# A change to a kernel

A Trainium2 kernel in Tile. Each change is traced through the code before it is run; then its result is given, and at the end why.

## The inputs

From the reference program:

~~~python
kernel_name = 'mk_cond_seq_d4_seqx_r4_1508e6'
~~~

The reference program's inputs, by name, type and shape:

~~~text
x: float32 [32, 256, 256]
cond_2048: float32 [32, 512]
cond_1024: float32 [32, 256]
mask_BxS_ik0: int32 [32, 256]
mask_BxS_ff1: float32 [32, 256]
mask_BxSx1_fk1: float32 [32, 256, 1]
L0_cond_norm_scale: float32 [256]
L0_cond_norm_bias: float32 [256]
L0_cond_Wq: float32 [256, 256]
L0_cond_bq: float32 [256]
L0_cond_Wk: float32 [256, 256]
L0_cond_bk: float32 [256]
L0_cond_Wv: float32 [256, 256]
L0_cond_bv: float32 [256]
L0_cond_film_emb_W: float32 [512, 512]
L0_cond_film_emb_b: float32 [512]
L0_cond_film_norm_scale: float32 [256]
L0_cond_film_norm_bias: float32 [256]
L0_cond_film_out_W: float32 [256, 256]
L0_cond_film_out_b: float32 [256]
L1_cond_norm_w: float32 [256]
L1_cond_norm_b: float32 [256]
L1_cond_q_w: float32 [256, 256]
L1_cond_q_b: float32 [256]
L1_cond_k_w: float32 [256, 256]
L1_cond_k_b: float32 [256]
L1_cond_v_w: float32 [256, 256]
L1_cond_v_b: float32 [256]
L1_cond_emb_w: float32 [512, 512]
L1_cond_emb_b: float32 [512]
L1_cond_sb_norm_w: float32 [256]
L1_cond_sb_norm_b: float32 [256]
L1_cond_out_w: float32 [256, 256]
L1_cond_out_b: float32 [256]
L2_cond_norm1_g: float32 [256]
L2_cond_norm1_b: float32 [256]
L2_cond_norm2_g: float32 [256]
L2_cond_norm2_b: float32 [256]
L2_cond_Wx: float32 [512, 256]
L2_cond_bx: float32 [512]
L2_cond_Wz: float32 [512, 256]
L2_cond_bz: float32 [512]
L2_cond_Wf: float32 [256, 512]
L2_cond_bf: float32 [256]
L2_cond_Wada: float32 [768, 512]
L2_cond_bada: float32 [768]
L2_cond_Wc1: float32 [512, 512]
L2_cond_bc1: float32 [512]
L2_cond_Wc2: float32 [512, 512]
L2_cond_bc2: float32 [512]
L2_cond_Wdbc1: float32 [96, 512]
L2_cond_Wdt1: float32 [512, 64]
L2_cond_bdt1: float32 [512]
L2_cond_Alog1: float32 [512, 16]
L2_cond_Dp1: float32 [512]
L2_cond_Wdbc2: float32 [96, 512]
L2_cond_Wdt2: float32 [512, 64]
L2_cond_bdt2: float32 [512]
L2_cond_Alog2: float32 [512, 16]
L2_cond_Dp2: float32 [512]
L3_cond_ln_w: float32 [256]
L3_cond_ln_b: float32 [256]
L3_cond_Wq: float32 [256, 256]
L3_cond_bq: float32 [256]
L3_cond_Wk: float32 [256, 256]
L3_cond_bk: float32 [256]
L3_cond_Wv: float32 [256, 256]
L3_cond_bv: float32 [256]
L3_cond_W_emb: float32 [512, 512]
L3_cond_b_emb: float32 [512]
L3_cond_ln2_w: float32 [256]
L3_cond_ln2_b: float32 [256]
L3_cond_W_out: float32 [256, 256]
L3_cond_b_out: float32 [256]
~~~

## The kernel

This version passes the check below. Parts that the changes do not touch are left out, as marked.

~~~python
from contextlib import ExitStack
import concourse.bass as bass
import concourse.tile as tile
from concourse import mybir
from concourse.masks import make_identity
from concourse._compat import with_exitstack
F32 = mybir.dt.float32
I32 = mybir.dt.int32
AF = mybir.ActivationFunctionType
ALU = mybir.AluOpType
AX = mybir.AxisListType
# ... lines 12 to 19 stand in the diff
    ("ng2", 2), ("nb2", 2), ("bx", 4), ("bz", 4), ("bc1", 4), ("bc2", 4),
    ("bdt1", 4), ("bdt2", 4), ("dp1", 4), ("dp2", 4),
    ("ng3", 2), ("nb3", 2), ("fg3", 2), ("fb3", 2), ("fe3", 4),
]
_COL = {}
for _n, _w in _COLS:
# ... lines 26 to 43 stand in the diff
    nc.gpsimd.memset(nhalf, -0.5)
    def load(name, shape, src, eng=None, pool=None, **kw):
# ... lines 46 to 56 stand in the diff
    for i, name in enumerate(("bo0", "bo1", "bf", "bo3")):
        r, j = divmod(_ROWS.index(name), 3)
        nc.scalar.dma_start(out=brow[32 * i : 32 * i + 1], in_=a["rows"][r : r + 1, j])
    def bias_row(i):
        at = slice(32 * i, 32 * i + 1)
        return brow[at], ones[at]
    def wtile(name, k, m):
        return const.tile([P, k, m], F32, name="w_" + name)
    def wsrc(name):
        return a[name].rearrange("(k p) m -> p k m", p=P)
    wo = [const.tile([P, 2, 256], F32, name=f"wo{i}") for i in range(3)]
    wfo = wtile("wf", 4, 256)
    blocks = load("blocks", [P, 2, P], a["blocks"])
    w0 = {n: wtile(n + "0", 2, 256) for n in ("wk", "wv", "wq")}
    w3 = {n: wtile(n + "3", 2, 256) for n in ("wk", "wv", "wq")}
    w1 = {"wq": wtile("wq1", 2, 512), "wk": wtile("wk1", 2, 512), "wv": wtile("wv1", 2, 256)}
    wx = wtile("wx", 2, 512)
    wcz = [wtile(f"wcz{d}", 2, 512) for d in range(2)]
    wdm = [wtile(f"wdm{d}", 2, R + 1 + N) for d in range(2)]
    wbt = [wtile(f"wbt{d}", 2, N) for d in range(2)]
    wdp = wtile("wdp", 2, 512)
    wdt = const.tile([R + 1, 2, 512], F32, name="wdt")
    aneg = [const.tile([P, 4, N], F32, name=f"alog{i}") for i in (1, 2)]
    mm = const.tile([2 * B, 3, D], F32, name="mm")
    mod, mb = mm[B : 2 * B], mm[0:B]
# ... lines 82 to 89 stand in the diff
        wraw = {}
        for n in ("wk0", "wv0", "wq0"):
            wraw[n] = load("r" + n, [P, 2, 256], wsrc(n), pool=pre)
        for n, m in (("wq1", 512), ("wk1", 512), ("wv1", 256)):
            wraw[n] = load("r" + n, [P, 2, m], wsrc(n), nc.scalar, pre)
        def col(name, i=None):
            o, w = _COL[name]
            return cols[:, o : o + w] if i is None else cols[:, o + i : o + i + 1]
        cond = load("cond", [B, 512], a["cond"], pool=pre)
        m0i = load("m0i", [B, S], a["mask0"], nc.scalar, pre, dtype=I32)
        m1 = load("m1", [B, S], a["mask1"], nc.scalar, pre)
        m3 = load("m3", [B, S], a["mask3"], nc.scalar, pre)
        wf = {}
        for l in (0, 1, 3):
            wf[l] = load(f"fw{l}", [P, 4, 512], a[f"film{l}"].rearrange("(k p) m -> p k m", p=P), pool=pre, tag="fw", bufs=1)
        for i, n in enumerate(("wo0", "wo1", "wo3")):
            nc.scalar.dma_start(out=wo[i], in_=wsrc(n))
        wraw["wz"] = load("rwz", [P, 2, 512], wsrc("wz"), nc.scalar, pre)
        wc = [load(f"rwc{i}", [P, 4, 512], wsrc(f"wc{i}"), nc.scalar, pre, tag="rwc", bufs=1) for i in (1, 2)]
        wdbc = [load(f"rwdbc{i}", [P, 4, 96], wsrc(f"wdbc{i}"), nc.scalar, pre) for i in (1, 2)]
        for i in (1, 2):
            nc.scalar.dma_start(out=wdt[0:R, i - 1, :], in_=a[f"wdt{i}"])
            nc.scalar.dma_start(out=aneg[i - 1], in_=a[f"alog{i}"].rearrange("(c p) n -> p c n", p=P))
        wraw["wx"] = load("rwx", [P, 2, 512], wsrc("wx"), nc.scalar, pre)
        for n in ("wk3", "wv3", "wq3"):
            wraw[n] = load("r" + n, [P, 2, 256], wsrc(n), nc.scalar, pre)
        nc.scalar.dma_start(out=wfo, in_=wsrc("wf"))
        wada = load("wada", [P, 4, 768], a["wada"].rearrange("(k p) m -> p k m", p=P), nc.sync, pre)
        bada = load("bada", [1, 768], a["bada"], nc.sync, pre)
        g1 = load("g1", [B, D], a["n1g"].to_broadcast([B, D]), nc.sync, pre)
        b1 = load("b1", [B, D], a["n1b"].to_broadcast([B, D]), nc.sync, pre)
        at1 = pre.tile([1, 256], F32, name="at1")
        nc.gpsimd.memset(at1, 0.0)
        nc.gpsimd.memset(at1[:, 255:256], 1.0)
        last = pre.tile([P, P], F32, name="last")
        nc.gpsimd.memset(last, 0.0)
        nc.gpsimd.memset(last[:, P - 1 : P], 1.0)
        at64 = pre.tile([P, R + 1], F32, name="at64")
        nc.gpsimd.memset(at64, 0.0)
        nc.gpsimd.memset(at64[:, R : R + 1], 1.0)
        def fold_of(l):
            f = pre.tile([P, 2, 256], F32, tag="fold", name=f"fold{l}", bufs=2)
            v = pre.tile([P, 1], F32, tag="foldv", name="foldv", bufs=2)
            nc.gpsimd.memset(f, 0.0)
            for k in range(2):
                nc.vector.tensor_scalar(f[:, k, k * P : (k + 1) * P], ident, col(f"ng{l}", k), None, ALU.mult)
            nc.vector.scalar_tensor_tensor(v, ident[:, P - 1 : P], -1.0, col(f"ng{l}", 1), ALU.mult, ALU.mult)
            nc.vector.tensor_scalar(f[:, 1, 0:255], f[:, 1, 0:255], v, None, ALU.add)
# ... lines 138 to 140 left out
        def diag_cols(name):
            t = pre.tile([P, 4, P], F32, tag="dcol", name="dcol", bufs=2)
            nc.vector.tensor_tensor(
                t, ident.unsqueeze(1).to_broadcast([P, 4, P]), col(name).unsqueeze(2).to_broadcast([P, 4, P]), ALU.mult
            )
            return t
        def fold(f, w, m, dst, brow_=None, bcol=None):
            for c in range(2):
                ps = bank()[:, :m]
# ... lines 150 to 154 left out
                if biased and bcol is None:
# ... lines 156 to 161 left out
                nc.any.tensor_copy(dst[:, c, :], ps)
        f = fold_of(0)
        for n in ("wk", "wv", "wq"):
# ... lines 165 to 170 left out
        ps = bank()
# ... lines 172 to 175 left out
        for l in (0, 1, 3):
            ps = bank()
            pv = ps[:, :128].rearrange("p (c b) -> p c b", b=B)
# ... lines 179 to 204 left out
        ps = bank()
        for i in range(3):
            for c in range(2):
                o = (2 * i + c) * B
                nc.tensor.transpose(ps[:, o : o + B], mv_[:, i, c * P : (c + 1) * P], ident[:B, :B])
        nc.vector.tensor_copy(valid.rearrange("p i c b -> p (i c b)"), ps[:, : 6 * B])
        f = fold_of(1)
        fold(f, wraw["wq1"], 512, w1["wq"], bcol="qb1")
        fold(f, wraw["wk1"], 512, w1["wk"], bcol="kb1")
        fold(f, wraw["wv1"], 256, w1["wv"], brow_="bv1")
        ada = pre.tile([B, 768], F32, name="ada")
        for lo, n in ((0, 512), (512, 256)):
            ps = bank()
            for k in range(4):
                nc.tensor.matmul(ps[:B, :n], scT[:, k, :], wada[:, k, lo : lo + n], start=k == 0, stop=False)
            nc.tensor.matmul(ps[:B, :n], ones[0:1, :B], bada[0:1, lo : lo + n], start=False, stop=True)
            nc.vector.tensor_copy(ada[:, lo : lo + n], ps[:B, :n])
        nc.vector.tensor_scalar(ada[:, 256:512], ada[:, 256:512], 1.0, None, ALU.add)
        nc.vector.tensor_tensor(mod[:, 0, :], ada[:, 256:512], g1, ALU.mult)
        nc.vector.tensor_tensor(mod[:, 1, :], ada[:, 256:512], b1, ALU.mult)
        nc.vector.tensor_tensor(mod[:, 1, :], mod[:, 1, :], ada[:, 0:256], ALU.add)
        nc.vector.tensor_copy(mod[:, 2, :], ada[:, 512:768])
        f = fold_of(2)
        wzt = pre.tile([P, 4, 256], F32, name="wzt")
        for e in range(4):
            ps = bank()[:, :256]
# ... lines 231 to 234 left out
            nc.any.tensor_copy(wzt[:, e, :], ps)
        bz = wzt[:, :, 255:256].rearrange("p e o -> p (e o)")
        nc.vector.tensor_tensor(bz, bz, col("bz"), ALU.add)
        dpt = pre.tile([P, 4, 256], F32, name="dpt")
        for d in range(2):
            wct = pre.tile([P, 4, 256], F32, tag="wct", name="wct")
            for e in range(4):
                ps = bank()[:, :256]
# ... lines 243 to 246 left out
                nc.any.tensor_copy(wct[:, e, :], ps)
            bcz = wct[:, :, 255:256].rearrange("p e o -> p (e o)")
            nc.vector.tensor_tensor(bcz, bcz, col(f"bc{d + 1}"), ALU.add)
            for e in range(4):
                if d == 0:
                    nc.vector.tensor_scalar(dpt[:, e, :], wct[:, e, :], col("dp1", e), None, ALU.mult)
                else:
                    nc.vector.scalar_tensor_tensor(
                        dpt[:, e, :], wct[:, e, :], col("dp2", e), dpt[:, e, :], ALU.mult, ALU.add
                    )
            for src_, dst in ((wct, wcz[d]),) if d == 0 else ((wct, wcz[d]), (dpt, wdp)):
                for c in range(2):
                    ps = bank()
                    for e in range(4):
                        nc.tensor.transpose(ps[:, e * P : (e + 1) * P], src_[:, e, c * P : (c + 1) * P], ident)
                    nc.any.tensor_copy(dst[:, c, :], ps)
            for c in range(2):
                ps = bank()[:, :96]
# ... lines 265 to 268 left out
                nc.vector.tensor_copy(wdm[d][:, c, 0:R], ps[:, 0:R])
                nc.vector.tensor_copy(wbt[d][:, c, :], ps[:, R : R + N])
                nc.vector.tensor_copy(wdm[d][:, c, R + 1 :], ps[:, R + N :])
            nc.vector.memset(wdm[d][:, 0, R : R + 1], 0.0)
            nc.vector.tensor_copy(wdm[d][:, 1, R : R + 1], ident[:, P - 1 : P])
            ps = bank()
            nc.tensor.matmul(
                ps[: R + 1], at64, diag_cols(f"bdt{d + 1}").rearrange("p c q -> p (c q)"), start=True, stop=True
            )
            nc.vector.tensor_copy(wdt[R : R + 1, d, :], ps[R : R + 1])
        fold(f, wraw["wx"], 512, wx, bcol="bx")
        nc.vector.tensor_scalar(wfo, wfo, 0.5, None, ALU.mult)
        for t in aneg:
            nc.scalar.activation(t, t, AF.Exp)
            nc.vector.tensor_scalar(t, t, -1.0, None, ALU.mult)
        f = fold_of(3)
# ... lines 285 to 323 stand in the diff
        ps = bank()
# ... lines 325 to 340 stand in the diff
        yield
        return xT
    def tok_proj(xT, w, bias=None, nk=2):
        ps = bank()
# ... lines 345 to 355 stand in the diff
        yn = work(ch, 0)
        normed(yn, y, nm, rs)
        yield
        ps = turn(yn)
# ... lines 360 to 375 stand in the diff
        dh = D // heads
        hc = heads // 2
        kp = bank()
# ... lines 379 to 420 stand in the diff
        qT = copy_of(turn(qe), work(ch, 4))
        yield
        ap = bank()
        lhs, rhs = (kS, vS) if k_first else (vS, kS)
# ... lines 425 to 460 stand in the diff
        yield
# ... lines 462 to 469 stand in the diff
                for j in range(2):
# ... lines 471 to 513 stand in the diff
        for g2 in range(2):
            av = None
            for h8 in range(8):
                h = 8 * g2 + h8
                g, j = divmod(h, 4)
# ... lines 519 to 534 stand in the diff
                yield
            yT = copy_of(av, work(ch, 2))
            yield
# ... lines 538 to 546 stand in the diff
            yield
# ... lines 548 to 659 stand in the diff
        diags[b, d, k] = t
    def scan(b, d):
# ... lines 662 to 738 stand in the diff
        yield from act_of(b)
        if b + 1 < B:
            yield from front(b + 1)
    for _ in front(0):
        pass
    for b in range(B):
        chains = [(back(b - 1), 1)] if b > 0 else []
        chains.append((ahead(b), 2))
        for d in range(2):
            if d == 1:
                while 1 not in state[b] or "act" not in state[b]:
                    next(chains[-1][0])
            for _ in scan(b, d):
                for chain, units in chains:
                    for _ in range(units):
                        next(chain, None)
        for chain, _ in chains:
            for _ in chain:
# ... lines 757 to 762 stand in the diff
    z = {k: np.asarray(v) for k, v in i.items()}
    def heads(w):
        w = w.reshape(-1, 16, 16)
        return np.concatenate([w, np.zeros(w.shape, f)], -1)
    def head_cols(v, one):
        v = heads(v)
        v[:, :, one] = 1.0
        return v.reshape(512)
# ... lines 771 to 787 left out
    at = np.arange(128)
    pat = np.zeros((B, 128), f)
    pat[:, 16::32] = 1.0
    o = {
        "x": z["x"], "cond": z["cond_2048"],
        "mask0": z["mask_BxS_ik0"], "mask1": z["mask_BxS_ff1"], "mask3": z["mask_BxSx1_fk1"].reshape(B, S),
        "cols": np.concatenate([c[n].reshape(w, 128) for n, w in _COLS]).T,
# ... lines 795 to 801 left out
        "wz": z["L2_cond_Wz"].T, "wx": z["L2_cond_Wx"].T, "wf": z["L2_cond_Wf"].T,
# ... lines 803 to 807 left out
        "blocks": np.stack([(at[:, None] // n == at[None] // n).astype(f) for n in (16, 32)], 1),
        "pat": pat,
    }
    return {k: np.ascontiguousarray(v) for k, v in o.items()}
def kernel(**inputs):
# ... lines 813 to 815 left out
    arrays, args = {}, {}
    for name, v in _arrays(inputs).items():
        arrays[f"in_{name}_dram"] = v
        args[name] = nc.dram_tensor(
            f"in_{name}_dram", v.shape, mybir.dt.from_np(v.dtype), kind="ExternalInput"
        ).ap()
    out = nc.dram_tensor("out_0_dram", (B, S, D), F32, kind="ExternalOutput").ap()
    with tile.TileContext(nc) as tc:
        cond_seq_kernel(tc, args, out)
    r = _run(nc, [arrays], core_ids=[0])
    return r.results[0]["out_0_dram"]
~~~

## The check

Each version is built for the chip and then run in the instruction-level simulator with its race detector on. The run must end, and the outputs must be finite and agree with the reference within bounds. A version can fail by a data race, a semaphore race, a deadlock, NaN or inf, wrong values, a read of memory that it has not written, or a refusal by the build. The simulator fills memory that was never written with NaN and refuses most reads of bytes that still belong to an earlier tile. Tile gives a tile its slot at its first write; tiles of one tag take their slots in the order in which the code first writes them, while other ready work may be reordered; a deadlock over slots is found when the kernel is built.

## Change 1, to the kernel above

~~~diff
--- before.py
+++ after.py
@@ -12,8 +12,6 @@
 P = 128
 B, S, D, E, N, R = 32, 256, 256, 512, 16, 64
 EPS = 1e-5
-DIAGS = 9
-HBUFS = 4
 _COLS = [
     ("ng0", 2), ("nb0", 2), ("fg0", 2), ("fb0", 2), ("fe0", 4),
     ("ng1", 2), ("nb1", 2), ("fg1", 2), ("fb1", 2), ("fe1", 4), ("qb1", 4), ("kb1", 4),
@@ -26,18 +24,214 @@
     _COL[_n] = (sum(w for _, w in _COL.values()), _w)
 NCOL = sum(w for _, w in _COLS)
 _ROWS = ["bk0", "bk3", "bq0", "bv0", "bo0", "bv1", "bo1", "bf", "bq3", "bv3", "bo3"]
+_BUFFERS = [
+    ("x", 1, [P, 2, D]), ("x1", 1, [P, 2, D]), ("x2", 2, [P, 2, D]), ("xs", 1, [P, 2, D]), ("gate", 2, [P, D]),
+    ("xT2", 2, [P, 2, S]), ("u", 1, [P, 4, S]), ("dl", 2, [P, 4, S]), ("duT", 4, [P, 2, S]),
+    ("dbc", 1, [R + 1 + N, S]), ("dg", 9, [P, 2, 2, P]), ("cc", 3, [P, 2, S]), ("dA", 2, [P, 1025]),
+    ("h", 4, [P, 2, 2, S]), ("y", 1, [P, 4, S]), ("act", 1, [P, 4, S]),
+    ("qa", 1, [P, 4, S]), ("ka", 1, [P, 4, S]), ("va", 1, [P, 2, 16, 32]), ("ex", 2, [P, 2, S]), ("mT", 1, [16, S]),
+    ("xnf", 1, [P, 2, D]), ("xnb", 1, [P, 2, D]), ("wf", 5, [P, 2, D]), ("wb", 5, [P, 2, D]), ("at", 2, [P, 2, P]),
+    ("x3", 1, [P, 2, D]), ("xo", 1, [P, 2, D]),
+    ("st", 3, [P, 2, 6]), ("mv", 3, [P, 2, 2]), ("rs", 3, [P, 2]), ("nm", 3, [P, 2]), ("km", 3, [P, 2]),
+    ("ks", 3, [P, 2]), ("qm", 2, [P, 32]), ("rq", 2, [P, 32]), ("mx", 2, [P, 2, 16]),
+    ("rd", 2, [P, 2, 8]), ("bt", 2, [P, N // 2, 2, 2]),
+]
+_BANKS = [("dbu", 2, [P, 2, 2, S]), ("yp", 1, [P, 2, S]), ("g", 3, [P, 512])]
+_AHEAD = 700
+class View:
+    def __init__(self, tile_, ap):
+        self.tile, self.ap = tile_, ap
+    @property
+    def shape(self):
+        return self.ap.shape
+    def __getitem__(self, key):
+        return View(self.tile, self.ap[key])
+    def __getattr__(self, name):
+        f = getattr(self.ap, name)
+        return lambda *args, **kw: View(self.tile, f(*args, **kw))
+class Op:
+    __slots__ = ("engine", "name", "args", "kw", "takes", "frees", "after", "left", "next", "cost", "late", "locks", "end")
+class Tile:
+    __slots__ = ("name", "uses", "place", "ops")
+def _extent(ap):
+    (step, n), rest = ap.ap[0], ap.ap[1:]
+    at = ap.offset
+    pitch = max(step, 1)
+    lo = at % pitch if step else at
+    p0 = at // pitch if step else 0
+    hi = lo
+    for st, c in rest:
+        if st < 0:
+            lo += st * (c - 1)
+        else:
+            hi += st * (c - 1)
+    return p0, p0 + n, lo, hi + 1
+class Engine:
+    def __init__(self, plan, name):
+        self._plan, self._name = plan, name
+    def __getattr__(self, method):
+        return lambda *args, **kw: self._plan.add(self._name, method, args, kw)
+class Plan:
+    def __init__(self, nc):
+        self.nc = nc
+        self.buffers, self.ops = {}, []
+        for name in ("tensor", "vector", "scalar", "gpsimd", "sync"):
+            setattr(self, name, Engine(self, name))
+    def place(self, name, tiles):
+        self.buffers[name] = tiles
+    def tile(self, name):
+        t = Tile()
+        t.name, t.uses, t.place, t.ops = name, [], None, 0
+        return View(t, self.buffers[name][0][:])
+    def add(self, engine, method, args, kw):
+        op = Op()
+        op.engine, op.name, op.args, op.kw = engine, method, args, kw
+        op.takes, op.frees, op.next, op.left, op.end = [], [], [], 0, None
+        views = [(v, i == 0) for i, v in enumerate(args)] + [(v, k in ("out", "accum_out")) for k, v in kw.items()]
+        before = {}
+        for v, writes in views:
+            if not isinstance(v, View):
+                continue
+            t, e = v.tile, _extent(v.ap)
+            for o, w, x in t.uses:
+                if (w or writes) and o is not op and e[0] < x[1] and x[0] < e[1] and e[2] < x[3] and x[2] < e[3]:
+                    before[id(o)] = o
+            t.uses.append((op, writes, e))
+        for o in before.values():
+            o.next.append(op)
+            op.left += 1
+        op.cost, op.late = _cost(engine, method, views)
+        op.locks = _locks(engine, method, views)
+        self.ops.append(op)
+        return op
+    def emit(self):
+        place(self)
+def _space(v):
+    return "P" if v.tile.name in ("g", "dbu", "yp") else "S" if v.tile.name != "cd" else "D"
+def _elements(v):
+    n = 1
+    for c in v.shape[1:]:
+        n *= c
+    return n
+def _cost(engine, method, views):
+    tiles = [(v, w) for v, w in views if isinstance(v, View)]
+    n = max([_elements(v) for v, w in tiles if w] or [0])
+    if engine == "sync":
+        return 0.06, 2.6
+    if engine == "tensor":
+        if method == "transpose":
+            return 0.11, 0.25
+        return max(0.065, n / 1170), 0.25
+    if engine == "scalar":
+        ptr = sum(1 for v, _ in views if not isinstance(v, (View, float, int)) and getattr(v, "shape", (0, 0))[1:] == (1,))
+        return 0.2 + n / 1400 + 0.05 * ptr, 0.1
+    n = max(_elements(v) for v, _ in tiles)
+    if engine == "gpsimd":
+        if method == "tensor_tensor":
+            return (0.7 if n < 8 else 0.12 + n * 0.00223), 0.1
+        return 0.2 + n / 1000, 0.1
+    if method == "tensor_tensor_scan":
+        return 0.15 + n / 480, 0.08
+    return 0.1 + n / 940, 0.08
+def _locks(engine, method, views):
+    if engine != "vector":
+        return False
+    tiles = [(v, w) for v, w in views if isinstance(v, View)]
+    if any(_space(v) == "P" for v, _ in tiles):
+        return False
+    return method not in ("bn_stats", "bn_aggr", "tensor_reduce", "reciprocal")
+def place(plan):
+    ops, nc = plan.ops, plan.nc
+    for i, op in enumerate(ops):
+        op.after = 0.0
+        seen = set()
+        for v in list(op.args) + list(op.kw.values()):
+            if isinstance(v, View) and id(v.tile) not in seen:
+                seen.add(id(v.tile))
+                v.tile.ops += 1
+                op.takes.append(v.tile)
+    rank = {id(op): i for i, op in enumerate(ops)}
+    free = {name: [(0.0, i) for i in range(len(ts))] for name, ts in plan.buffers.items()}
+    queue = {name: [] for name in plan.buffers}
+    for op in ops:
+        for t in op.takes:
+            if not t.uses:
+                continue
+            t.uses = None
+            queue[t.name].append(t)
+    for ts in queue.values():
+        ts.reverse()
+    until = dict.fromkeys(("tensor", "vector", "scalar", "gpsimd", "sync"), 0.0)
+    ready = [op for op in ops if not op.left]
+    done = 0
+    order = []
+    first = 0
+    while done < len(ops):
+        while ops[first].end is not None:
+            first += 1
+        best = None
+        for op in ready:
+            r = rank[id(op)]
+            if r > first + _AHEAD:
+                continue
+            at = max(op.after, until[op.engine])
+            if op.locks:
+                at = max(at, until["gpsimd"])
+            held = False
+            for t in op.takes:
+                if t.place is None:
+                    n = len(free[t.name])
+                    if not n or (n == 1 and queue[t.name][-1] is not t):
+                        held = True
+                        break
+                    at = max(at, min(free[t.name])[0])
+            if held:
+                continue
+            key = (at if at > until[op.engine] + 0.02 else until[op.engine], r)
+            if best is None or key < best[0]:
+                best = (key, at, op)
+        (_, at, op) = best
+        ready.remove(op)
+        for t in op.takes:
+            if t.place is None:
+                f = min(free[t.name])
+                free[t.name].remove(f)
+                t.place = f[1]
+                ts = queue[t.name]
+                if ts[-1] is t:
+                    while ts and ts[-1].place is not None:
+                        ts.pop()
+        op.end = at + op.cost
+        until[op.engine] = op.end
+        if op.locks:
+            until["gpsimd"] = max(until["gpsimd"], op.end)
+        for t in op.takes:
+            t.ops -= 1
+            if not t.ops:
+                free[t.name].append((op.end + op.late, t.place))
+        for o in op.next:
+            o.after = max(o.after, op.end if o.engine == op.engine and op.engine != "sync" else op.end + op.late)
+            o.left -= 1
+            if not o.left:
+                ready.append(o)
+        order.append(op)
+        done += 1
+    def real(v):
+        if not isinstance(v, View):
+            return v
+        t = plan.buffers[v.tile.name][v.tile.place][:]
+        return bass.AP(t.tensor, v.ap.offset, v.ap.ap)
+    for op in order:
+        getattr(getattr(nc, op.engine), op.name)(
+            *[real(v) for v in op.args], **{k: real(v) for k, v in op.kw.items()}
+        )
+    return order
 @with_exitstack
 def cond_seq_kernel(ctx: ExitStack, tc: tile.TileContext, a: dict, out: bass.AP):
     nc = tc.nc
     PSUM = bass.MemoryType.PSUM
     const = ctx.enter_context(tc.tile_pool(name="const", bufs=1))
-    small = ctx.enter_context(tc.tile_pool(name="small", bufs=3))
-    psU = ctx.enter_context(tc.tile_pool(name="psU", bufs=2, space=PSUM))
-    psY = ctx.enter_context(tc.tile_pool(name="psY", bufs=1, space=PSUM))
-    psG = ctx.enter_context(tc.tile_pool(name="psG", bufs=3, space=PSUM))
     dram = ctx.enter_context(tc.tile_pool(name="dram", bufs=1, space=bass.MemoryType.DRAM))
-    def bank():
-        return psG.tile([P, 512], F32, tag="g", name="g")
     ident = const.tile([P, P], F32, name="ident")
     make_identity(nc, ident)
     nhalf = const.tile([P, 2], F32, name="nhalf")
@@ -46,11 +240,6 @@
         t = (pool or const).tile(shape, kw.pop("dtype", F32), name=name, **kw)
         (eng or nc.sync).dma_start(out=t, in_=src)
         return t
-    x_tiles = {}
-    def load_x(b):
-        t = const.tile([P, 2, D], F32, name="x") if not x_tiles else x_tiles["tile"]
-        nc.sync.dma_start(out=t, in_=a["x"][b].rearrange("(c p) d -> p c d", p=P))
-        x_tiles["tile"] = t
     ones = const.tile([P, P], F32, name="ones")
     nc.gpsimd.memset(ones, 1.0)
     brow = const.tile([P, 256], F32, name="brow")
@@ -82,8 +271,9 @@
     valid = const.tile([P, 3, 2, B], F32, name="valid")
     film = {}
     mrow = dram.tile([B, S], F32, name="mrow")
-    with tc.tile_pool(name="pre", bufs=1) as pre:
-        load_x(0)
+    with tc.tile_pool(name="pre", bufs=1) as pre, tc.tile_pool(name="psS", bufs=4, space=PSUM) as psS:
+        def bank():
+            return psS.tile([P, 512], F32, tag="g", name="g")
         cols = load("cols", [P, NCOL], a["cols"], pool=pre)
         rows = pre.tile([1, 11, 256], F32, name="rows")
         nc.scalar.dma_start(out=rows, in_=a["rows"].rearrange("i j d -> (i j) d")[0:11].unsqueeze(0))
@@ -285,39 +475,43 @@
         for n in ("wk", "wv", "wq"):
             fold(f, wraw[n + "3"], 256, w3[n], brow_="b" + n[1] + "3")
     wk = ctx.enter_context(tc.tile_pool(name="wk", bufs=1))
-    big = ctx.enter_context(tc.tile_pool(name="big", bufs=2))
-    dA_tiles = []
-    for i in range(2):
-        t = big.tile([P, 1025], F32, name=f"dA{i}", bufs=1)
+    ps = ctx.enter_context(tc.tile_pool(name="ps", bufs=1, space=PSUM))
+    q = Plan(nc)
+    for name, n, shape in _BUFFERS:
+        q.place(name, [wk.tile(shape, F32, name=f"{name}{i}") for i in range(n)])
+    for name, n, shape in _BANKS:
+        q.place(name, [ps.tile(shape, F32, name=f"{name}{i}") for i in range(n)])
+    q.place("cd", [dram.tile([N, S], F32, name=f"cd{i}") for i in range(3)])
+    for t in q.buffers["dA"]:
         nc.gpsimd.memset(t[:, 0:1025:256], 0.0)
-        dA_tiles.append(t)
-    va = wk.tile([P, 2, 16, 32], F32, name="va")
-    nc.gpsimd.memset(va, 0.0)
-    nc.gpsimd.memset(va[:, :, :, 16:17], 1.0)
-    xn_tiles = {}
+    for t in q.buffers["va"]:
+        nc.gpsimd.memset(t, 0.0)
+        nc.gpsimd.memset(t[:, :, :, 16:17], 1.0)
     for ch in ("f", "b"):
-        xn_tiles[ch] = wk.tile([P, 2, 256], F32, name=f"xn{ch}")
-        nc.gpsimd.memset(xn_tiles[ch][:, :, 255:256], 1.0)
+        for t in q.buffers["xn" + ch]:
+            nc.gpsimd.memset(t[:, :, 255:256], 1.0)
+    def bank():
+        return q.tile("g")
     def work(ch, slot, cols=D):
-        return wk.tile([P, 2, cols], F32, tag=f"{ch}{slot}", name=f"{ch}{slot}")
+        return q.tile("w" + ch if cols == D else "at")
     def stats(src, negate=True):
-        st = small.tile([P, 2, 6], F32, tag="st", name="st")
-        mv = small.tile([P, 2, 2], F32, tag="mv", name="mv")
-        rs = small.tile([P, 2], F32, tag="rs", name="rs")
+        st = q.tile("st")
+        mv = q.tile("mv")
+        rs = q.tile("rs")
         for c in range(2):
-            nc.vector.bn_stats(st[:, c, :], src[:, c, :])
+            q.vector.bn_stats(st[:, c, :], src[:, c, :])
         for c in range(2):
-            nc.vector.bn_aggr(mv[:, c, :], st[:, c, :])
-        nc.gpsimd.tensor_scalar(rs, mv[:, :, 1], EPS, None, ALU.add)
-        nc.gpsimd.tensor_tensor(rs, rs, nhalf, ALU.pow)
+            q.vector.bn_aggr(mv[:, c, :], st[:, c, :])
+        q.gpsimd.tensor_scalar(rs, mv[:, :, 1], EPS, None, ALU.add)
+        q.gpsimd.tensor_tensor(rs, rs, nhalf, ALU.pow)
         if not negate:
             return mv, rs
-        nm = small.tile([P, 2], F32, tag="nm", name="nm")
-        nc.gpsimd.tensor_scalar(nm, mv[:, :, 0], -1.0, None, ALU.mult)
+        nm = q.tile("nm")
+        q.gpsimd.tensor_scalar(nm, mv[:, :, 0], -1.0, None, ALU.mult)
         return nm, rs
     def normed(dst, src, nm, rs, n=D):
         for c in range(2):
-            nc.gpsimd.tensor_scalar(
+            q.gpsimd.tensor_scalar(
                 dst[:, c, 0:n], src[:, c, 0:n], nm[:, c : c + 1], rs[:, c : c + 1], ALU.add, ALU.mult
             )
     def turn(src):
@@ -325,16 +519,16 @@
         for i in range(2):
             for j in range(2):
                 o = i * 256 + j * P
-                nc.tensor.transpose(ps[:, o : o + P], src[:, j, i * P : (i + 1) * P], ident)
+                q.tensor.transpose(ps[:, o : o + P], src[:, j, i * P : (i + 1) * P], ident)
         return ps
     def flat(t):
         return t.rearrange("p a b -> p (a b)")
     def copy_of(ps, t):
-        nc.scalar.copy(flat(t), ps)
+        q.scalar.copy(flat(t), ps)
         return t
     def norm_T(ch, src, dst=None):
         nm, rs = stats(src)
-        xn = xn_tiles[ch]
+        xn = q.tile("xn" + ch)
         normed(xn, src, nm, rs, D - 1)
         yield
         xT = copy_of(turn(xn), dst or work(ch, 1))
@@ -345,11 +539,11 @@
         for t in range(2):
             o = ps[:, t * 256 : (t + 1) * 256]
             for k in range(nk):
-                nc.tensor.matmul(
+                q.tensor.matmul(
                     o, xT[:, k, t * P : (t + 1) * P], w[:, k, :], start=k == 0, stop=bias is None and k == nk - 1
                 )
             if bias is not None:
-                nc.tensor.matmul(o, bias[1], bias[0], start=False, stop=True)
+                q.tensor.matmul(o, bias[1], bias[0], start=False, stop=True)
         return ps
     def film_out(ch, y, x, l, b, w, bias, dst):
         nm, rs = stats(y)
@@ -360,16 +554,16 @@
         fg, fb = film[l]
         hh = work(ch, 2)
         for c in range(2):
-            nc.scalar.activation(
+            q.scalar.activation(
                 hh[:, c, :], ps[:, c * 256 : (c + 1) * 256], AF.Identity,
                 bias=fb[:, c, b : b + 1], scale=fg[:, c, b : b + 1],
             )
-        nc.scalar.activation(ps, flat(hh), AF.Tanh)
-        yield
-        nc.vector.scalar_tensor_tensor(flat(hh), ps, 1.0, flat(hh), ALU.add, ALU.mult)
+        q.scalar.activation(ps, flat(hh), AF.Tanh)
+        yield
+        q.vector.scalar_tensor_tensor(flat(hh), ps, 1.0, flat(hh), ALU.add, ALU.mult)
         yield
         ps = tok_proj(hh, w, bias)
-        nc.vector.tensor_tensor(flat(dst), ps, flat(x), ALU.add)
+        q.vector.tensor_tensor(flat(dst), ps, flat(x), ALU.add)
         yield
     def linear_attention(ch, x, l, mi, b, w, heads, block, dst, k_first):
         xT = yield from norm_T(ch, x)
@@ -379,42 +573,42 @@
         for c in range(2):
             o = kp[:, c * 256 : (c + 1) * 256]
             for k in range(2):
-                nc.tensor.matmul(o, w["wk"][:, k, c * P : (c + 1) * P], xT[:, k, :], start=k == 0, stop=False)
-            nc.tensor.matmul(o, ident[0:B, b : b + 1].to_broadcast([B, P]), mb[:, mi, :], start=False, stop=True)
-        yield
-        km = small.tile([P, 2], F32, tag="km", name="km")
-        ks = small.tile([P, 2], F32, tag="ks", name="ks")
-        nc.vector.tensor_reduce(km, kp.rearrange("p (c s) -> p c s", c=2), AX.X, ALU.max, negate=True)
-        nc.gpsimd.tensor_scalar(km, km, 1e29, None, ALU.min)
+                q.tensor.matmul(o, w["wk"][:, k, c * P : (c + 1) * P], xT[:, k, :], start=k == 0, stop=False)
+            q.tensor.matmul(o, ident[0:B, b : b + 1].to_broadcast([B, P]), mb[:, mi, :], start=False, stop=True)
+        yield
+        km = q.tile("km")
+        ks = q.tile("ks")
+        q.vector.tensor_reduce(km, kp.rearrange("p (c s) -> p c s", c=2), AX.X, ALU.max, negate=True)
+        q.gpsimd.tensor_scalar(km, km, 1e29, None, ALU.min)
         ek = work(ch, 0)
         for c in range(2):
-            nc.scalar.activation(
+            q.scalar.activation(
                 ek[:, c, :], kp[:, c * 256 : (c + 1) * 256], AF.Exp, bias=km[:, c : c + 1], scale=1.0,
                 accum_out=ks[:, c : c + 1],
             )
-        nc.vector.reciprocal(ks, ks)
+        q.vector.reciprocal(ks, ks)
         if not k_first:
             for c in range(2):
-                nc.gpsimd.tensor_scalar(ek[:, c, :], ek[:, c, :], ks[:, c : c + 1], None, ALU.mult)
+                q.gpsimd.tensor_scalar(ek[:, c, :], ek[:, c, :], ks[:, c : c + 1], None, ALU.mult)
         yield
         qp = tok_proj(xT, w["wq"])
         nh = 2 * heads
-        qm = small.tile([P, nh], F32, tag="qm", name="qm")
-        rq = small.tile([P, nh], F32, tag="rq", name="rq")
+        qm = q.tile("qm")[:, 0:nh]
+        rq = q.tile("rq")[:, 0:nh]
         qe = work(ch, 3)
         pv = qp.rearrange("p (h d) -> p h d", d=dh)
-        nc.vector.tensor_reduce(qm, pv, AX.X, ALU.max)
-        nc.vector.tensor_tensor(
+        q.vector.tensor_reduce(qm, pv, AX.X, ALU.max)
+        q.vector.tensor_tensor(
             qe.rearrange("p t (h d) -> p (t h) d", d=dh), pv, qm.unsqueeze(2).to_broadcast([P, nh, dh]), ALU.subtract
         )
-        nc.scalar.activation(qe, qe, AF.Exp)
+        q.scalar.activation(qe, qe, AF.Exp)
         yield
         kS = copy_of(turn(ek), work(ch, 2))
         yield
         vS = work(ch, 0)
         vp = tok_proj(xT, w["wv"])
         for t in range(2):
-            nc.scalar.activation(
+            q.scalar.activation(
                 vS[:, t, :], vp[:, t * 256 : (t + 1) * 256], AF.Copy, bias=0.0, scale=valid[:, mi, t, b : b + 1]
             )
         yield
@@ -425,36 +619,36 @@
         for c in range(2):
             sl = slice(c * P, (c + 1) * P)
             for s in range(2):
-                nc.tensor.matmul(ap[:, sl], lhs[:, s, sl], rhs[:, s, sl], start=s == 0, stop=s == 1)
+                q.tensor.matmul(ap[:, sl], lhs[:, s, sl], rhs[:, s, sl], start=s == 0, stop=s == 1)
         for t in range(2):
             for c in range(2):
                 o = 256 + t * heads + c * hc
-                nc.tensor.matmul(
+                q.tensor.matmul(
                     ap[:, o : o + hc], qT[:, c, t * P : (t + 1) * P], blocks[:, block, 0:P:dh], start=True, stop=True
                 )
         at = work(ch, 5, P)
         if k_first:
             for c in range(2):
-                nc.vector.scalar_tensor_tensor(
+                q.vector.scalar_tensor_tensor(
                     at[:, c, :], ap[:, c * P : (c + 1) * P], ks[:, c : c + 1], blocks[:, block, :],
                     ALU.mult, ALU.mult,
                 )
         else:
-            nc.vector.tensor_tensor(
+            q.vector.tensor_tensor(
                 at, ap[:, :256].rearrange("p (c d) -> p c d", c=2),
                 blocks[:, block : block + 1, :].to_broadcast([P, 2, P]), ALU.mult,
             )
-        nc.vector.reciprocal(rq, ap[:, 256 : 256 + nh])
+        q.vector.reciprocal(rq, ap[:, 256 : 256 + nh])
         yield
         yp = bank()
         for t in range(2):
             for c in range(2):
                 o = t * 256 + c * P
-                nc.tensor.matmul(
+                q.tensor.matmul(
                     yp[:, o : o + P], qT[:, c, t * P : (t + 1) * P], at[:, c, :], start=True, stop=True
                 )
         y = work(ch, 1)
-        nc.vector.tensor_tensor(
+        q.vector.tensor_tensor(
             y.rearrange("p t (h d) -> p (t h) d", d=dh), yp.rearrange("p (h d) -> p h d", d=dh),
             rq.unsqueeze(2).to_broadcast([P, nh, dh]), ALU.mult,
         )
@@ -462,8 +656,8 @@
         yield from film_out(ch, y, x, l, b, wo[0 if l == 0 else 2], bias_row(0 if l == 0 else 3), dst)
     def attention(ch, x, b, dst):
         xT = yield from norm_T(ch, x)
-        qa = wk.tile([P, 4, S], F32, name="qa")
-        ka = wk.tile([P, 4, S], F32, name="ka")
+        qa = q.tile("qa")
+        ka = q.tile("ka")
         for dst_, w in ((ka, w1["wk"]), (qa, w1["wq"])):
             for g2 in range(2):
                 ps = bank()
@@ -471,43 +665,44 @@
                     g = 2 * g2 + j
                     o = ps[:, j * 256 : (j + 1) * 256]
                     for k in range(2):
-                        nc.tensor.matmul(
+                        q.tensor.matmul(
                             o, w[:, k, g * P : (g + 1) * P], xT[:, k, :], start=k == 0, stop=k == 1
                         )
                 copy_of(ps, dst_[:, 2 * g2 : 2 * g2 + 2, :])
                 yield
             if dst_ is ka:
-                nc.sync.dma_start(
+                q.sync.dma_start(
                     out=ka[16:P:32], in_=mrow[b : b + 1, :].unsqueeze(1).to_broadcast([4, 4, S])
                 )
+        va = q.tile("va")
         vp = tok_proj(xT, w1["wv"])
         for t in range(2):
-            nc.scalar.activation(
+            q.scalar.activation(
                 va[:, t, :, 0:16], vp[:, t * 256 : (t + 1) * 256].rearrange("p (h d) -> p h d", d=16),
                 AF.Copy, bias=0.0, scale=valid[:, 1, t, b : b + 1],
             )
         yield
-        mx = small.tile([P, 2, 16], F32, tag="mx", name="mx", bufs=2)
-        mT = wk.tile([16, S], F32, name="mT")
+        mx = q.tile("mx")
+        mT = q.tile("mT")
         for h in range(16):
             g, j = divmod(h, 4)
             r = slice(32 * j, 32 * j + 17)
             ps = bank()
             for t in range(2):
-                nc.tensor.matmul(
+                q.tensor.matmul(
                     ps[:, t * 256 : (t + 1) * 256], qa[r, g, t * P : (t + 1) * P], ka[r, g, :], start=True, stop=True
                 )
-            nc.vector.tensor_reduce(
+            q.vector.tensor_reduce(
                 mx[:, :, h], ps.rearrange("p (t s) -> p t s", t=2), AX.X, ALU.max, negate=True
             )
             if h % 2:
                 yield
         ps = bank()
         for t in range(2):
-            nc.tensor.transpose(ps[:16, t * P : (t + 1) * P], mx[:, t, :], ident)
-        nc.scalar.copy(mT, ps[:16, :256])
+            q.tensor.transpose(ps[:16, t * P : (t + 1) * P], mx[:, t, :], ident)
+        q.scalar.copy(mT, ps[:16, :256])
         for g in range(4):
-            nc.sync.dma_start(out=qa[17:P:32, g, :], in_=mT[4 * g : 4 * g + 4, :])
+            q.sync.dma_start(out=qa[17:P:32, g, :], in_=mT[4 * g : 4 * g + 4, :])
         yield
         yield
         y = work(ch, 1)
@@ -519,16 +714,16 @@
                 r = slice(32 * j, 32 * j + 18)
                 ps = bank()
                 for m in range(2):
-                    nc.tensor.matmul(
+                    q.tensor.matmul(
                         ps[:, m * 256 : (m + 1) * 256], ka[r, g, m * P : (m + 1) * P], qa[r, g, :],
                         start=True, stop=True,
                     )
-                ex = wk.tile([P, 2, S], F32, name="ex", bufs=2)
-                nc.scalar.activation(flat(ex), ps, AF.Exp)
+                ex = q.tile("ex")
+                q.scalar.activation(flat(ex), ps, AF.Exp)
                 if av is None:
                     av = bank()
                 for m in range(2):
-                    nc.tensor.matmul(
+                    q.tensor.matmul(
                         av[32 * j : 32 * j + 32, (h8 // 4) * 256 : (h8 // 4 + 1) * 256], va[:, m, h, :], ex[:, m, :],
                         start=m == 0, stop=m == 1,
                     )
@@ -538,9 +733,9 @@
             ps = turn(yT)
             yield
             pv = ps.rearrange("p (t h d) -> p t h d", t=2, d=32)
-            rd = small.tile([P, 2, 8], F32, tag="rd", name="rd")
-            nc.vector.reciprocal(rd, pv[:, :, :, 16])
-            nc.vector.tensor_tensor(
+            rd = q.tile("rd")
+            q.vector.reciprocal(rd, pv[:, :, :, 16])
+            q.vector.tensor_tensor(
                 y[:, :, g2 * P : (g2 + 1) * P].rearrange("p t (h d) -> p t h d", d=16), pv[:, :, :, 0:16],
                 rd.unsqueeze(3).to_broadcast([P, 2, 8, 16]), ALU.mult,
             )
@@ -548,112 +743,111 @@
         yield from film_out(ch, y, x, 1, b, wo[1], bias_row(1), dst)
     state = {}
     def front(b):
-        x0 = x_tiles["tile"]
-        x1 = wk.tile([P, 2, D], F32, name="x1")
+        x0 = q.tile("x")
+        q.sync.dma_start(out=x0, in_=a["x"][b].rearrange("(c p) d -> p c d", p=P))
+        x1 = q.tile("x1")
         yield from linear_attention("f", x0, 0, 0, b, w0, 16, 0, x1, False)
-        if b + 1 < B:
-            load_x(b + 1)
-        x2 = wk.tile([P, 2, D], F32, name="x2", bufs=2)
+        x2 = q.tile("x2")
         yield from attention("f", x1, b, x2)
         sel = ident[B : 2 * B, B + b : B + b + 1].to_broadcast([B, P])
         mv, rs = stats(x2, negate=False)
         gh = bank()
-        nc.tensor.matmul(gh, sel, mod[:, 0:2, :].rearrange("b i d -> b (i d)"), start=True, stop=True)
-        xs = wk.tile([P, 2, D], F32, name="xs")
+        q.tensor.matmul(gh, sel, mod[:, 0:2, :].rearrange("b i d -> b (i d)"), start=True, stop=True)
+        xs = q.tile("xs")
         for c in range(2):
-            nc.vector.scalar_tensor_tensor(
+            q.vector.scalar_tensor_tensor(
                 xs[:, c, :], x2[:, c, :], mv[:, c, 0:1], gh[:, 0:256], ALU.subtract, ALU.mult
             )
-            nc.vector.scalar_tensor_tensor(
+            q.vector.scalar_tensor_tensor(
                 xs[:, c, :], xs[:, c, :], rs[:, c : c + 1], gh[:, 256:512], ALU.mult, ALU.add
             )
         yield
         gp = bank()
-        nc.tensor.matmul(gp[:, :256], sel, mod[:, 2, :], start=True, stop=True)
-        gate = wk.tile([P, D], F32, name="gate", bufs=2)
-        nc.scalar.copy(gate, gp[:, :256])
-        xT = wk.tile([P, 2, S], F32, name="xT2", bufs=2)
+        q.tensor.matmul(gp[:, :256], sel, mod[:, 2, :], start=True, stop=True)
+        gate = q.tile("gate")
+        q.scalar.copy(gate, gp[:, :256])
+        xT = q.tile("xT2")
         yield from norm_T("f", xs, xT)
-        nc.gpsimd.tensor_tensor(xs, xs, gate.unsqueeze(1).to_broadcast([P, 2, D]), ALU.mult)
-        nc.gpsimd.tensor_tensor(x2, x2, xs, ALU.add)
+        q.gpsimd.tensor_tensor(xs, xs, gate.unsqueeze(1).to_broadcast([P, 2, D]), ALU.mult)
+        q.gpsimd.tensor_tensor(x2, x2, xs, ALU.add)
         state[b] = {"x": x2, "gate": gate, "xT": xT}
         yield from project(b, 0)
     def project(b, d):
         xT = state[b]["xT"]
         ps = bank()
         for k in range(2):
-            nc.tensor.matmul(ps[: R + 1 + N, :256], wdm[d][:, k, :], xT[:, k, :], start=k == 0, stop=k == 1)
+            q.tensor.matmul(ps[: R + 1 + N, :256], wdm[d][:, k, :], xT[:, k, :], start=k == 0, stop=k == 1)
         for t in range(2):
             for k in range(2):
-                nc.tensor.matmul(
+                q.tensor.matmul(
                     ps[:, 256 + t * N : 256 + (t + 1) * N], xT[:, k, t * P : (t + 1) * P], wbt[d][:, k, :],
                     start=k == 0, stop=k == 1,
                 )
-        dbc = big.tile([R + 1 + N, S], F32, name="dbc", bufs=1)
-        bt = small.tile([P, N // 2, 2, 2], F32, tag="bt", name="bt", bufs=2)
-        nc.scalar.copy(dbc, ps[: R + 1 + N, :256])
-        nc.vector.tensor_copy(
+        dbc = q.tile("dbc")
+        bt = q.tile("bt")
+        q.scalar.copy(dbc, ps[: R + 1 + N, :256])
+        q.vector.tensor_copy(
             bt, ps[:, 256 : 256 + 2 * N].rearrange("p (t k j) -> p k t j", t=2, j=2)
         )
-        cd = dram.tile([N, S], F32, tag="cd", name="cd", bufs=2)
-        nc.sync.dma_start(out=cd, in_=dbc[R + 1 :, :])
-        yield
-        u = big.tile([P, 4, S], F32, name="u", bufs=1)
+        cd = q.tile("cd")
+        q.sync.dma_start(out=cd, in_=dbc[R + 1 :, :])
+        yield
+        u = q.tile("u")
         for e2 in range(2):
             ps = bank()
             for j in range(2):
                 e = 2 * e2 + j
                 for k in range(2):
-                    nc.tensor.matmul(
+                    q.tensor.matmul(
                         ps[:, j * 256 : (j + 1) * 256], wcz[d][:, k, e * P : (e + 1) * P], xT[:, k, :],
                         start=k == 0, stop=k == 1,
                     )
             copy_of(ps, u[:, 2 * e2 : 2 * e2 + 2, :])
             yield
-        dl = big.tile([P, 4, S], F32, name="dl")
+        dl = q.tile("dl")
         zs = []
         for e2 in range(2):
             ps = bank()
             for j in range(2):
                 e = 2 * e2 + j
-                nc.tensor.matmul(
+                q.tensor.matmul(
                     ps[:, j * 256 : (j + 1) * 256], wdt[:, d, e * P : (e + 1) * P], dbc[0 : R + 1, :],
                     start=True, stop=True,
                 )
             zs.append(ps)
         for e2 in range(2):
-            nc.scalar.activation(flat(dl[:, 2 * e2 : 2 * e2 + 2, :]), zs[e2], AF.Softplus)
-        yield
-        nc.gpsimd.tensor_tensor(u, u, dl, ALU.mult)
+            q.scalar.activation(flat(dl[:, 2 * e2 : 2 * e2 + 2, :]), zs[e2], AF.Softplus)
+        yield
+        q.gpsimd.tensor_tensor(u, u, dl, ALU.mult)
         duT = []
         for e2 in range(2):
             yield
             ps = turn(u[:, 2 * e2 : 2 * e2 + 2, :])
-            duT.append(copy_of(ps, big.tile([P, 2, S], F32, name="duT", bufs=4)))
+            duT.append(copy_of(ps, q.tile("duT")))
         state[b][d] = (bt, cd, dl, duT)
         yield
     def act_of(b):
         xT = state[b]["xT"]
-        act = big.tile([P, 4, S], F32, name="act", bufs=1)
+        act = q.tile("act")
         state[b]["act"] = act
         for e2 in range(2):
             ps = bank()
             for j in range(2):
                 e = 2 * e2 + j
                 for k in range(2):
-                    nc.tensor.matmul(
+                    q.tensor.matmul(
                         ps[:, j * 256 : (j + 1) * 256], wx[:, k, e * P : (e + 1) * P], xT[:, k, :],
                         start=k == 0, stop=k == 1,
                     )
             dst = flat(act[:, 2 * e2 : 2 * e2 + 2, :])
-            nc.scalar.activation(dst, ps, AF.Tanh, bias=0.0, scale=0.5)
-            nc.vector.scalar_tensor_tensor(dst, dst, 1.0, ps, ALU.add, ALU.mult)
+            q.scalar.activation(dst, ps, AF.Tanh, bias=0.0, scale=0.5)
+            q.vector.scalar_tensor_tensor(dst, dst, 1.0, ps, ALU.add, ALU.mult)
             yield
     diags = {}
     def diag(b, d, k):
         bt = state[b][d][0]
-        t = big.tile([P, 2, 2, P], F32, name="dg", bufs=DIAGS)
-        nc.gpsimd.affine_select(
+        t = q.tile("dg")
+        q.gpsimd.affine_select(
             out=t.rearrange("p t n q -> p (t n) q"),
             in_=bt[:, k].rearrange("p t n -> p (t n)").unsqueeze(2).to_broadcast([P, 4, P]), pattern=[[0, 4], [-1, P]], compare_op=ALU.is_equal, fill=0.0, base=0, channel_multiplier=1,
         )
@@ -662,77 +856,77 @@
         s = state[b]
         bt, cd, dl, duT = s[d]
         if d == 0:
-            s["y"] = big.tile([P, 4, S], F32, name="y", bufs=1)
+            s["y"] = q.tile("y")
         y = s["y"]
         for cp in range(2):
-            yp = psY.tile([P, 2, S], F32, name="yp")
+            yp = q.tile("yp")
             yf = yp.rearrange("p c s -> p (c s)")
             ysl = flat(y[:, 2 * cp : 2 * cp + 2, :])
             if d == 0:
                 for c in range(2):
                     e = 2 * cp + c
                     for k in range(2):
-                        nc.tensor.matmul(
+                        q.tensor.matmul(
                             yp[:, c, :], wdp[:, k, e * P : (e + 1) * P], s["xT"][:, k, :],
                             start=c == 0 and k == 0, stop=False,
                         )
             else:
-                nc.tensor.matmul(yf, ident, ysl, start=True, stop=False)
+                q.tensor.matmul(yf, ident, ysl, start=True, stop=False)
             for k in range(N // 2):
                 if cp == 0 and (b, d, k) not in diags:
                     diag(b, d, k)
                 dg = diags[b, d, k] if cp == 0 else diags.pop((b, d, k))
-                cc = big.tile([P, 2, S], F32, name="cc", bufs=3)
-                nc.sync.dma_start(out=cc, in_=cd[2 * k : 2 * k + 2, :].partition_broadcast(P))
-                dbu = psU.tile([P, 2, 2, S], F32, name="dbu")
+                cc = q.tile("cc")
+                q.sync.dma_start(out=cc, in_=cd[2 * k : 2 * k + 2, :].partition_broadcast(P))
+                dbu = q.tile("dbu")
                 for c in range(2):
                     for t in range(2):
-                        nc.tensor.matmul(
+                        q.tensor.matmul(
                             dbu[:, c, :, t * P : (t + 1) * P], duT[cp][:, t, c * P : (c + 1) * P],
                             dg[:, t].rearrange("p n q -> p (n q)"), start=True, stop=True,
                         )
-                dA = dA_tiles[k % 2]
+                dA = q.tile("dA")
                 for c in range(2):
                     for j in range(2):
                         o = (2 * c + j) * S + 1
-                        nc.scalar.activation(
+                        q.scalar.activation(
                             dA[:, o : o + S - 1], dl[:, 2 * cp + c, 1 - d : S - d], AF.Exp, bias=0.0,
                             scale=aneg[d][:, 2 * cp + c, 2 * k + j : 2 * k + j + 1],
                         )
-                h = big.tile([P, 2, 2, S], F32, name="h", bufs=HBUFS)
+                h = q.tile("h")
                 hf = h.rearrange("p c n s -> p (c n s)")
                 uf = dbu.rearrange("p c n s -> p (c n s)")
                 if d == 0:
-                    nc.vector.tensor_tensor_scan(hf, dA[:, 0:1024], uf, 0.0, ALU.mult, ALU.add)
+                    q.vector.tensor_tensor_scan(hf, dA[:, 0:1024], uf, 0.0, ALU.mult, ALU.add)
                 else:
-                    nc.vector.tensor_tensor_scan(
+                    q.vector.tensor_tensor_scan(
                         hf[:, ::-1], dA[:, 1:1025][:, ::-1], uf[:, ::-1], 0.0, ALU.mult, ALU.add
                     )
                 hn = h.rearrange("p c n s -> p c (n s)")
-                nc.gpsimd.tensor_tensor(
+                q.gpsimd.tensor_tensor(
                     hn, hn, cc.rearrange("p n s -> p (n s)").unsqueeze(1).to_broadcast([P, 2, 2 * S]), ALU.mult
                 )
                 for n in range(2):
-                    nc.tensor.matmul(
+                    q.tensor.matmul(
                         yp, ident, h[:, :, n, :], start=False, stop=k == N // 2 - 1 and n == 1
                     )
                 yield
             if d == 0:
-                nc.scalar.copy(ysl, yf)
+                q.scalar.copy(ysl, yf)
             else:
-                nc.vector.tensor_tensor(ysl, yf, flat(s["act"][:, 2 * cp : 2 * cp + 2, :]), ALU.mult)
+                q.vector.tensor_tensor(ysl, yf, flat(s["act"][:, 2 * cp : 2 * cp + 2, :]), ALU.mult)
     def back(b):
         s = state.pop(b)
         ps = tok_proj(s["y"], wfo, bias_row(2), nk=4)
-        x3 = wk.tile([P, 2, D], F32, name="x3")
-        nc.vector.tensor_tensor(
+        x3 = q.tile("x3")
+        q.vector.tensor_tensor(
             x3, ps.rearrange("p (c d) -> p c d", c=2), s["gate"].unsqueeze(1).to_broadcast([P, 2, D]), ALU.mult
         )
-        nc.gpsimd.tensor_tensor(x3, x3, s["x"], ALU.add)
-        yield
-        xo = wk.tile([P, 2, D], F32, name="xo")
+        q.gpsimd.tensor_tensor(x3, x3, s["x"], ALU.add)
+        yield
+        xo = q.tile("xo")
         yield from linear_attention("b", x3, 3, 2, b, w3, 8, 1, xo, True)
-        nc.sync.dma_start(out=out[b].rearrange("(c p) d -> p c d", p=P), in_=xo)
+        q.sync.dma_start(out=out[b].rearrange("(c p) d -> p c d", p=P), in_=xo)
         yield
     def ahead(b):
         yield from project(b, 1)
@@ -757,6 +951,8 @@
                 pass
     for _ in back(B - 1):
         pass
+    with tc.manual_schedule():
+        q.emit()
 def _arrays(i):
     import numpy as np
     f = np.float32
~~~

### Trace

1. The diff, in order.
- Header: `DIAGS` and `HBUFS` go. `_BUFFERS`, `_BANKS` and `_AHEAD = 700` come in, with a planner (`View`, `Op`, `Tile`, `_extent`, `Plan`, `place`).
- Pools: `small`, `big`, `psU`, `psY`, `psG` go. Setup gets `psS` (4 banks), closed before `ps` opens (dbu 2 tiles of 4 KiB, yp 1 bank, g 3 banks).
- Body: instructions on the loop tiles go to `q.<engine>`, which records them. Loop tiles become virtual, taken from lists such as `cc` 3, `g` 3, `cd` 3 (DRAM).
- x load moves into `front`. `va` and `xn` become planned tiles.
- End: `q.emit()` under `tc.manual_schedule()`. It sorts the recorded operations and emits them in that order.

2. PSUM space. dbu takes 2 × 2 banks, yp 1 and g 3, which is 8 of 8, with `psS` already closed. This closes.

3. What orders two recorded operations? Only `add`: a dependence arises when one of the two writes and `e[0] < x[1] and x[0] < e[1] and e[2] < x[3] and x[2] < e[3]`. Where it is missed, `place` may emit the consumer first. Tile then sees that emitted order as program order, so it cannot restore the intended one. Correctness therefore rests on `_extent`.

4. `_extent` on an ordinary SBUF slice, `u[:, 2:4, :]` of a [P, 4, 256] tile: step 1024, offset 512, giving lo 512, p0 0, hi 1024. Correct. The reversed scan views take the `st < 0` branch, which lowers lo. Correct.

5. `_extent` on the DRAM tile `cd` of [16, 256]. The write is `q.sync.dma_start(out=cd, in_=dbc[R + 1 :, :])`, with pattern [[256,16],[1,256]]: p0 0, end 16, lo 0, hi 256. The read is `cd[2 * k : 2 * k + 2, :].partition_broadcast(P)`, with pattern [[0,128],[256,2],[1,256]] at offset 512k. Step 0 gives p0 0, end 128, lo = 512k and hi = 512k + 512.
- k=0: 0..512 against 0..256 overlaps, so the dependence is kept.
- k=1: 512..1024 against 0..256 does not overlap. No dependence.
- k=7: 3584..4096. No dependence.
The write is described in rows and columns, the read in flat elements. Seven of every eight reads of `cd` have no edge from the DMA that fills it.

6. Does anything else hold back the k=1 read? Its only other View is `cc`, for which this DMA is the first use. So `op.left` is 0 and it enters `ready` at the start. The gates in `place` are these.
- The window `r > first + _AHEAD`. A count of `front(0)` gives about 90 operations for linear attention, 215 for attention, 30 for modulation and 35 for `project`, near 370. The k=1 load of the first scan then lies near rank 400, inside 700 while `first` is 0.
- The slot test on `cc`: three free, so n = 3 and not held. For k=2, n = 2 and not held. For k=3, n = 1 and the queue head is k=0's tile, so it is held.
- `cd`: not yet placed, three free, so this read itself takes the slot.
- Time: sync has only the x load ahead at 0.06 µs per issue, so `at` is about 0.06 to 0.2, while the `cd` write waits for the whole front of batch 0.
So `cc` for k=1 and k=2 is chosen within the first few sync operations. The emitted list has the read of `cd` rows 2:6 long before `cd` is written at all.

7. Does a later piece repair it? `real` only substitutes the tile and the order is final. The three `cd` tiles get no initial write: only `dA`, `va`, `xnf` and `xnb` get a memset. So the first reads touch DRAM that nothing has written. Finding: an unwritten read on the very first batch.

8. The same extent for strided partitions: `q.sync.dma_start(out=ka[16:P:32], ...)`. Row is 1024 and step 32768, so pitch is 32768, offset 16384 gives lo 16384, p0 0, end 4. The copies into `ka` have lo below 1024, so no edge forms. This mask DMA has no View input (`mrow` is a constant tile), so it too is ready at once and can precede `copy_of(ps, dst_[...])`, which then overwrites row 16. That would give wrong values where the mask row is not zero, met later than step 7.

9. Likewise `qa[17:P:32, g, :]` gets lo 17408 + 256g. The score matmuls `qa[r, g, :]` have lo 256g, so they have no edge from this DMA and may be placed before the row of maxima arrives. Another misordering.

10. Can `place` stop with `best` None before emission? `gh` has only constant inputs, so its first matmul can take a `g` slot early and keep it until `x2` is ready. Two slots remain: `av` holds one and the score banks cycle through the last in queue order, since n == 1 admits only the head. For batch 0, `gh(1)` lies near rank 1200, outside the window until `gh(0)` is released. A three-way hold with `ap` of the back chain, whose first matmuls need `kS` and `vS` but whose later ones need `qT`, is conceivable in later batches. The printed lines do not show it happening, so it stays open as a possibility of deadlock.

11. Operands and engines. Signatures are passed through unchanged. gpsimd receives `mv`, `rs`, `km`, `u`, `h` and `x3`, all SBUF, and PSUM views stay with vector, scalar and tensor. The Trainium skill's PSUM page says GpSimd cannot touch PSUM; no new call does so. `accum_out` is counted as a write. `start=False` matmuls are writes to the same view, so their order is kept.

12. Weighing. Step 7 follows from plain arithmetic and a greedy choice that finds sync idle: the broadcast read of `cd` for k=1 precedes the only write of it. Steps 8 and 9 would at most give finite errors, but the unwritten read comes first and is caught as such, or else shows as NaN flowing through `cc` into `h`. The slot deadlock of step 10 would come first but is only possible. The forecast is a failure by a read of memory that was never written.

Verdict before the run: it reads memory that it has not written, or goes out of bounds (chance of passing: 4 in 100).

### Result

The version produced NaN or inf.

~~~text
NonfiniteError: cd0_714 has 65536 nan elements, 100%
~~~

## Trying a fix

Steps 5 to 7 found this: the 65536 nan elements, 100%, in `cd0_714` match a broadcast read of P × 2 × S = 128 × 2 × 256 elements of a `cd` tile not yet written. A repair needs flat DRAM extents, true partition pitches (steps 8, 9) and program order within PSUM banks.

~~~diff
--- before.py
+++ after.py
@@ -54,10 +54,10 @@
 class Tile:
     __slots__ = ("name", "uses", "place", "ops")
-def _extent(ap):
-    (step, n), rest = ap.ap[0], ap.ap[1:]
-    at = ap.offset
-    pitch = max(step, 1)
-    lo = at % pitch if step else at
-    p0 = at // pitch if step else 0
+def _extent(name, pitch, ap):
+    p0, p1, lo, rest = 0, P, ap.offset, ap.ap
+    if name != "cd":
+        (step, n), rest = ap.ap[0], ap.ap[1:]
+        p0, lo = divmod(ap.offset, pitch)
+        p1 = p0 + (n - 1) * step // pitch + 1
     hi = lo
     for st, c in rest:
@@ -66,5 +66,7 @@
         else:
             hi += st * (c - 1)
-    return p0, p0 + n, lo, hi + 1
+    if name in ("g", "dbu", "yp"):
+        return 0, P, lo // 512 * 512, hi // 512 * 512 + 512
+    return p0, p1, lo, hi + 1
 class Engine:
     def __init__(self, plan, name):
@@ -93,5 +95,6 @@
             if not isinstance(v, View):
                 continue
-            t, e = v.tile, _extent(v.ap)
+            t = v.tile
+            e = _extent(t.name, self.buffers[t.name][0][:].ap[0][0], v.ap)
             for o, w, x in t.uses:
                 if (w or writes) and o is not op and e[0] < x[1] and x[0] < e[1] and e[2] < x[3] and x[2] < e[3]:
~~~

The write of `cd` now spans 0 to 4096, so all sixteen broadcasts wait for it; the strided rows of `ka` and `qa` meet their matmuls. Whole-bank extents keep a `start=True` from falling between the two halves of another group, as `ap` and the four-step `tok_proj` would allow. The new edges follow program order and need no space. The early `gh` tile may still exhaust the three `g` slots, which is the main remaining risk. Chance of passing: 64 in 100.

The patched version passed the check.

The run confirms that the check passes with all three edits together; none was tested alone, and the patched version was not run on a chip. The patch cures the fault. It gives up some freedom: whole-bank boxes also order `av` matmuls in different partition groups, and strided boxes include the rows between. The feared exhaustion of `g` did not occur, but `place` still gives slots out of order while more than one is free.

## Why change 1 failed

`add` makes an edge only where two boxes overlap, so both must use the same coordinates. Change 1 described the fill of `cd` in rows and columns and its step-0 reads in flat elements. Before the change the fill stood ahead of the reads in code order, and Tile ordered them.

A chip would compute wrong values too: the emitted program loads `cc` from DRAM not yet filled, so stale bytes enter `h` (not run).

The trace in hindsight. The forecast named the right fault, though the run is classed as NaN and not as an unwritten read. Steps 5 to 7 decided it; step 12 allowed for NaN, expecting it in `cc` or `h`, and the message already meets it at the source tile.

One detail of step 6 is false: sync does not have only the x load ahead, since the mask DMA of step 8 is also ready at once and has a lower rank. That delays the k=1 read by one issue of 0.06 µs and leaves the finding as it is.

Step 11 looked at too little: the order of matmuls to one view is kept, but a `start=True` on other columns of the same bank had no edge to an open group. In `ap`, the second group could start once `vS[:, 0, :]` was written, clear the written-bits, and make the first group's later matmul overwrite. This was not run by itself.

Steps 8 and 9 hold by arithmetic, though their effect was not run. In the patched version `ka[16:P:32]` has a box over partitions 16 to 112 that starts at column 0.

Step 10 was a guess. Planning finished in both runs, and the patched version keeps the same slot rules.

To carry over. When a change replaces program order with its own dependence test and reordering, compute that test's boxes for step-0 broadcasts, strided partitions and DRAM tiles. A write and its read must be expressed in the same coordinates. In PSUM the test must also order a matmul that starts a group against other groups in the same bank and 32-partition quadrants, because it clears the written-bits there beyond its own columns. A box over the whole bank and all partitions does this, but is wider than the rule asks.
